# A change to a kernel

A Trainium2 kernel in raw Bass. Each change is traced through the code before it is run; then its result is given, and at the end why.

## The inputs

From the reference program:

~~~python
kernel_name = 'mk_xattn_ffn_d2_seqx_r4_db55a1'
~~~

The reference program's inputs, by name, type and shape:

~~~text
x: float32 [4, 1024, 256]
ctx_1024: float32 [4, 77, 256]
L0_xattn_Wg: float32 [256, 256]
L0_xattn_bg: float32 [256]
L0_xattn_Wo: float32 [256, 256]
L0_xattn_bo: float32 [256]
L0_ffn_W: float32 [8, 256, 256]
L0_ffn_b: float32 [8, 256]
L0_ffn_logits: float32 [8]
L0_ffn_u: float32 [8]
L1_xattn_Wq: float32 [256, 1024]
L1_xattn_Wk: float32 [256, 1024]
L1_xattn_Wv: float32 [256, 1024]
L1_xattn_Wo: float32 [1024, 256]
L1_ffn_w_gate: float32 [1024, 256]
L1_ffn_w_up: float32 [1024, 256]
L1_ffn_w_down: float32 [256, 1024]
~~~

## The kernel

This version passes the check below. Parts that the changes do not touch are left out, as marked.

~~~python
from contextlib import ExitStack
import concourse.bass as bass
from concourse import mybir
F32 = mybir.dt.float32
F32R = mybir.dt.float32r
BF16 = mybir.dt.bfloat16
U32 = mybir.dt.uint32
ALU = mybir.AluOpType
ACT = mybir.ActivationFunctionType
AX = mybir.AxisListType.X
P = 128
B, S, D = 4, 1024, 256
DC = D // P
NB = B * S // P
BPB = S // P
KEYS = 77
H, HD = 16, 64
HK = H * KEYS
NCH = -(-HK // P)
PAIRS = H // 2
BANK = 512
HEAD_GROUPS = ((0, 6), (6, 12), (12, 16))
T_GROUPS = ((0, 4), (4, 8), (8, 10))
OPS = 8
INNER = 1024
IC = INNER // P
EPS = 1e-5
MASKED = -3.0e38
MAGIC = 1.5 * 2.0 ** 23
QMAX = 127.0
CLIP = 1e-5
PADV = P - 1
def wait(eng, sem, count):
    if not (isinstance(count, int) and count <= 0):
        eng.wait_ge(sem, count)
def overlaps(j):
    return [p for p in range(PAIRS) if 2 * KEYS * p < P * (j + 1) and 2 * KEYS * (p + 1) > P * j]
def build(nc, x, cT_in, a_wg, a_bg, a_wo, a_bo, f_w, f_b, f_logits, f_u,
          b_wqT, b_wk, b_wv, b_wo, w_gateT, w_upT, w_downT, out):
    ctx = ExitStack()
    with ctx:
        def sem(name):
            return ctx.enter_context(nc.semaphore(name))
        def alloc(stack, name, shape, dt=F32):
            return stack.enter_context(nc.sbuf_tensor(name, shape, dt))
        xs = alloc(ctx, "xs", [P, NB, D])
        ident = alloc(ctx, "ident", [P, P])
# ... lines 48 to 52 left out
        meanvar = alloc(ctx, "meanvar", [P, 2, 2])
        var_eps = alloc(ctx, "var_eps", [P, 2, 1])
        rstd = alloc(ctx, "rstd", [P, 2, 1])
        shift = alloc(ctx, "shift", [P, 2, 1])
        xn = alloc(ctx, "xn", [P, 2, D])
        xT_hi = alloc(ctx, "xT_hi", [P, 2, DC, P], F32R)
        xT_lo = alloc(ctx, "xT_lo", [P, 2, DC, P], F32R)
# ... lines 60 to 71 left out
        FFN_BYTES = 3 * 2 * INNER * 2 + 3 * 2 * INNER * 4 + 2 * INNER * 6
# ... lines 73 to 90 left out
        gate_hi = alloc(pa, "gate_hi", [P, B, DC, KEYS + 1], F32R)
        gate_lo = alloc(pa, "gate_lo", [P, B, DC, KEYS + 1], F32R)
# ... lines 93 to 105 left out
        stats2 = alloc(pa, "stats2", [P, 2, 6])
        meanvar2 = alloc(pa, "meanvar2", [P, 2, 2])
        var_eps2 = alloc(pa, "var_eps2", [P, 2, 1])
        rstd2 = alloc(pa, "rstd2", [P, 2, 1])
        shift2 = alloc(pa, "shift2", [P, 2, 1])
        xn2 = alloc(pa, "xn2", [P, 2, D])
        x2T_hi = alloc(pa, "x2T_hi", [P, 2, DC, P], F32R)
        x2T_lo = alloc(pa, "x2T_lo", [P, 2, DC, P], F32R)
# ... lines 114 to 116 left out
        e0 = alloc(pa, "e0", [P, 2, KEYS])
# ... lines 118 to 131 left out
        meanvar3 = alloc(pb, "meanvar3", [P, 2, 2])
        var_eps3 = alloc(pb, "var_eps3", [P, 2, 1])
        rstd3 = alloc(pb, "rstd3", [P, 2, 1])
# ... lines 135 to 155 left out
        bank = [ctx.enter_context(nc.psum_tensor(f"bank{i}", [P, BANK], F32)) for i in range(8)]
# ... lines 157 to 164 left out
        a_stats, a_mv, a_eps, a_rstd, a_xn, a_T, a_Thi, a_Tlo, a_sc, a_nmax, a_exp, a_eT, a_eThi, a_eTlo, a_rden, a_pv = (
            sem("a_" + n) for n in ("stats", "mv", "eps", "rstd", "xn", "T", "Thi", "Tlo", "sc", "nmax", "exp", "eT",
                                    "eThi", "eTlo", "rden", "pv"))
        a_shift, f_shift = sem("a_shift"), sem("f_shift")
        f_x1, f_stats, f_mv, f_eps, f_rstd, f_xn, f_bias, f_T, f_Thi, f_Tlo, f_mm, f_x2 = (
            sem("f_" + n) for n in ("x1", "stats", "mv", "eps", "rstd", "xn", "bias", "T", "Thi", "Tlo", "mm", "x2"))
        b_stats, b_mv, b_eps, b_rstd, b_xn, b_T, b_Thi, b_Tlo, b_pv, b_x3 = (
            sem("b_" + n) for n in ("stats", "mv", "eps", "rstd", "xn", "T", "Thi", "Tlo", "pv", "x3"))
        n_stats, n_mv, n_eps, n_rstd, n_shift, n_xn, n_amax, n_c1, n_r1, n_ab = (
            sem("n_" + n) for n in ("stats", "mv", "eps", "rstd", "shift", "xn", "amax", "c1", "r1", "ab"))
# ... lines 175 to 182 left out
        c_gu = sem("c_gu")
        def pipeline(eng, step, depth, first=0, last=NB):
            start = first + depth + 2
            count = (last - start) // 2 * 2
            for t in range(first, start):
                step(t, t % 2, lambda k, t=t: first <= t - k < last)
            with eng.Fori(0, count // 2) as i:
                t = i * 2 + start
                step(t, start % 2, lambda k: True)
                step(t + 1, (start + 1) % 2, lambda k: True)
            for t in range(start + count, last + depth):
                step(t, t % 2, lambda k, t=t: first <= t - k < last)
        def stage_b(eng, step, at_batch, last_batch=True):
            def two_steps(t):
                step(t, 1, lambda k: True)
                step(t + 1, 0, lambda k: True)
# ... lines 199 to 212 left out
        def slot4(t, k):
            return slots4[(id4[0] - k) % 4]
        slots4, id4 = [0, 1, 2, 3], [0]
        def pipeline4(eng, step, depth, last=NB):
# ... lines 217 to 228 left out
        def wait_apart(eng, *needs):
            counts = [(sem_, n if isinstance(n, int) else eng.compute_val(n)) for sem_, n in needs]
            eng.wait_ge(consts, 4)
            for sem_, n in counts:
                wait(eng, sem_, n)
        T_SUM = (B - 1) * BPB + 8
        def batch_of(g):
            return g // BPB
        def block(tile, g):
            return tile[:, bass.ds(g, 1), :].rearrange("p o d -> p (o d)")
        N_GATE, N_CWO, N_K, N_V, N_M = DC, B, PAIRS, PAIRS, 2 * H
        FIRST_CWO = N_GATE
        FIRST_K = FIRST_CWO + N_CWO
        FIRST_M = FIRST_K + N_K
        FIRST_V = FIRST_M + N_M
        N_PREP = FIRST_V + N_V
        def low_parts(n):
            return min(n, FIRST_K) + min(max(n - FIRST_M, 0), N_M)
        PREP_BANKS = 7
        blk = ctx.enter_context(nc.Block())
        @blk.sync
        def _(sp):
# ... lines 251 to 254 left out
            sp.dma_start(wo0[:, :, :], a_wo.rearrange("(c p) n -> p c n", p=P)).then_inc(ld_a, 16)
            sp.dma_start(bo[:, :], a_bo.rearrange("(o n) -> o n", o=1).broadcast_to([KEYS, D])).then_inc(ld_a, 16)
            sp.dma_start(logit[:, :], f_logits.rearrange("(o n) -> o n", o=1)).then_inc(ld_pick, 16)
            sp.dma_start(uni[:, :], f_u.rearrange("(o n) -> o n", o=1)).then_inc(ld_pick, 16)
            sp.dma_start(wk[:, :, :], b_wk.rearrange("(c p) n -> p c n", p=P)).then_inc(ld_k, 16)
            sp.dma_start(wqT[:, :, :], b_wqT.rearrange("(c p) n -> p c n", p=P)).then_inc(ld_q, 16)
            xb = x.rearrange("b (g p) d -> b p g d", p=P)
            sp.dma_start(xs[:, 0:BPB, :], xb[0]).then_inc(ld_x[0], 16)
            sp.dma_start(wv[:, :, :], b_wv.rearrange("(c p) n -> p c n", p=P)).then_inc(ld_v, 16)
            sp.dma_start(wo1[:, :, :], b_wo.rearrange("(c p) n -> p c n", p=P)).then_inc(ld_wo, 16)
            for b in range(1, B):
                sp.dma_start(xs[:, b * BPB:(b + 1) * BPB, :], xb[b]).then_inc(ld_x[b], 16)
            sp.wait_ge(picked_ok, 1)
            op = sp.value_load(picked[0:1, 0:1], min_val=0, max_val=OPS - 1)
            sp.dma_start(wsel[:, :, :], f_w[bass.ds(op, 1), :, :].rearrange("o (c p) n -> p (o c) n", p=P)).then_inc(ld_sel, 16)
            sp.dma_start(bsel[:, :], f_b[bass.ds(op, 1), :].broadcast_to([P, D])).then_inc(ld_sel, 16)
            sp.wait_ge(b_sc, 3 * (B - 1) * BPB)
            for n, src in (("g", w_gateT), ("u", w_upT), ("d", w_downT)):
# ... lines 273 to 275 left out
            with sp.Fori(0, NB // 2) as i:
                for q in range(2):
                    sp.wait_ge(c_y, i * 2 + q + 1)
                    sp.dma_start(outb[bass.ds(i * 2 + q, 1), :, :].rearrange("o p d -> (o p) d"), y[:, q, :]).then_inc(st_out[q], 16)
            for q in range(2):
                sp.wait_ge(st_out[q], 16 * (NB // 2))
        @blk.gpsimd
        def _(pool):
            gp = nc.gpsimd
            gp.memset(ident[:, :], 0.0).then_inc(consts, 1)
            gp.memset(mhalf[:, :], -0.5).then_inc(consts, 1)
            gp.memset(ones[:, :], 1.0).then_inc(consts, 1)
            gp.memset(ones_b[:, :], 1.0).then_inc(consts, 1)
            pool.wait_ge(consts, 4)
            gp.affine_select(out=ident[:, :], in_=ident[:, :], compare_op=ALU.not_equal, fill=1.0, base=0,
                             pattern=[[-1, P]], channel_multiplier=1).then_inc(consts, 1)
            pool.wait_ge(consts, 5)
            gp.tensor_copy(ident_b[:, :], ident[:, :]).then_inc(consts, 1)
            def inverse_root(ready, mv, ve, rs, eps_done, done, g, par):
                wait_apart(pool, (ready, g + 1))
                gp.tensor_scalar(ve[:, par, :], mv[:, par, 1:2], EPS, 1.0, ALU.add, ALU.mult).then_inc(eps_done, 1)
                pool.wait_ge(eps_done, g + 1)
                gp.tensor_tensor(rs[:, par, :], ve[:, par, :], mhalf[:, :], ALU.pow).then_inc(done, 1)
            def norm_shift(mv, rs, sh, rstd_done, free, done, g, par):
                wait_apart(pool, (rstd_done, g + 1), (free, g - 1))
                gp.tensor_scalar(sh[:, par, :], mv[:, par, 0:1], rs[:, par, :], -1.0, ALU.mult, ALU.mult).then_inc(done, 1)
            def step_a(t, par, live):
                if live(6):
                    g = t - 6
                    pool.wait_ge(f_xn, g + 1)
                    if isinstance(g, int) and g == 0:
                        pool.wait_ge(ld_sel, 32)
                    gp.tensor_tensor(block(xs, g), block(xs, g), bsel[:, :], ALU.add).then_inc(f_bias, 1)
                if live(5):
                    inverse_root(f_mv, meanvar2, var_eps2, rstd2, f_eps, f_rstd, t - 5, (par + 1) % 2)
                    norm_shift(meanvar2, rstd2, shift2, f_rstd, f_xn, f_shift, t - 5, (par + 1) % 2)
                if live(0):
                    inverse_root(a_mv, meanvar, var_eps, rstd, a_eps, a_rstd, t, par)
                    norm_shift(meanvar, rstd, shift, a_rstd, a_xn, a_shift, t, par)
            pipeline(pool, step_a, 8)
            pool.drain().then_inc(phase, 1)
            pool.wait_ge(phase, 4)
            gp.memset(pair_vT[:, :, :], 0.0).then_inc(v_zero, 1)
            gp.memset(e[:, :, HK:NCH * P], 0.0).then_inc(e_pad, 1)
            pool.wait_ge(v_zero, 1)
            pool.wait_ge(e_pad, 1)
            def pair_values(b):
                for half in range(2):
                    rows = slice(half * HD, (half + 1) * HD)
                    at = PADV + half * KEYS
                    gp.tensor_copy(pair_vT[rows, :, at:at + KEYS],
                                   vT[rows, :, bass.ds(b, 1), :].rearrange("p c o k -> p c (o k)")).then_inc(v_pair, 1)
                    wait_apart(pool, (v_pair, 2 * b + half + 1))
            def step_b(t, par, live):
                if live(4):
                    inverse_root(n_mv, meanvar3, var_eps3, rstd3, n_eps, n_rstd, t - 4, par)
                    norm_shift(meanvar3, rstd3, shift3, n_rstd, n_ab, n_shift, t - 4, par)
                if live(0):
                    inverse_root(b_mv, meanvar, var_eps, rstd, b_eps, b_rstd, t, par)
                if live(2):
                    g, q = t - 2, par
                    for i, (h0, h1) in enumerate(HEAD_GROUPS):
                        pool.wait_ge(b_rden, 3 * g + i + 1)
                        eh = e[:, q, h0 * KEYS:h1 * KEYS].rearrange("p (h k) -> p h k", k=KEYS)
                        gp.tensor_tensor(eh, eh, rden[:, q, h0:h1].rearrange("p (h o) -> p h o", o=1).broadcast_to(
                            [P, h1 - h0, KEYS]), ALU.mult).then_inc(b_norm, 1)
                if isinstance(t, int) and t == T_SUM:
                    pool.wait_ge(w_abs, 1)
                    gp.partition_all_reduce(w_sum[:, :], abs_sum[:, :], P, bass.bass_isa.ReduceOp.add).then_inc(w_summed, 1)
            pair_values(0)
            stage_b(pool, step_b, lambda b: (pool.wait_ge(vw_mm, NCH * (b + 1)), pair_values(b + 1)), last_batch=False)
            pool.drain().then_inc(phase, 1)
            def step_c(t, par, live):
                if live(3):
                    g, q = t - 3, (par + 1) % 2
                    up = s_up[:, slot4(t, 3), :]
                    wait_apart(pool, (c_r2, g + 1), (c_hqf, g - 1))
                    gp.tensor_scalar(s_h[:, q, 0:1], r2[:, q, :], up, QMAX, ALU.mult, ALU.mult).then_inc(c_sh, 1)
                    wait_apart(pool, (c_sh, g + 1), (c_hT, 2 * (g - 1)))
                    gp.tensor_scalar(hq_f[:, q, :], h[:, q, :], s_h[:, q, 0:1], MAGIC, ALU.mult, ALU.add).then_inc(c_hqf, 1)
                    wait_apart(pool, (c_c2, g + 1), (c_y, g - 3))
                    gp.tensor_scalar(s_y[:, slot4(t, 3), :], c2[:, q, :], w_mean[:, 2:3], 1.0 / QMAX, ALU.mult,
                                     ALU.mult).then_inc(c_sy, 1)
            pipeline4(pool, step_c, 5)
        @blk.tensor
        def _(pe):
            mm = nc.tensor.matmul
            def split_mm(o, a_hi, a_lo, c_hi, c_lo, start, stop):
                mm(o, a_hi, c_hi, start=start, stop=False)
                mm(o, a_hi, c_lo, start=False, stop=False)
                return mm(o, a_lo, c_hi, start=False, stop=stop)
# ... lines 367 to 372 left out
            def free_bank():
                if n >= PREP_BANKS:
                    pe.wait_ge(prep_hi, n - PREP_BANKS + 1)
                    pe.wait_ge(prep_lo, low_parts(n - PREP_BANKS + 1))
                return bank[n % PREP_BANKS]
# ... lines 378 to 391 left out
            def project_context(w):
                nonlocal n
                for p in range(PAIRS):
                    o = free_bank()[:, 0:B * KEYS]
                    for c in range(DC):
                        last = mm(o, w[:, c, p * P:(p + 1) * P], cT[:, c, :], start=c == 0, stop=c == DC - 1)
                    last.then_inc(prep_mm, 1)
                    n += 1
# ... lines 400 to 403 left out
                rows = slice(HD * (hh % 2), HD * (hh % 2) + HD)
                pe.wait_ge(prep_hi, FIRST_K + hh // 2 + 1)
                for io in range(DC):
                    mm(free_bank()[:, 0:B * KEYS], wqT[rows, hh // 2, io * P:(io + 1) * P], kT[rows, hh // 2, :],
                       start=True, stop=True).then_inc(prep_mm, 1)
                    n += 1
            pe.wait_ge(ld_v, 16)
            project_context(wv)
            pe.wait_ge(prep_hi, N_PREP)
            pe.wait_ge(prep_lo, low_parts(N_PREP))
            pe.wait_ge(consts, 6)
            T1, SC, ET, PV, T2, FF = (bank[0], bank[6]), bank[1], bank[2], bank[3], (bank[4], bank[7]), bank[5]
            def step_a(t, par, live):
                if live(6):
                    g, q = t - 6, par
                    pe.wait_ge(f_xn, g + 1)
                    wait(pe, f_Tlo, g - 1)
                    for c in range(DC):
                        last = nc.tensor.transpose(T2[q][:, c * P:(c + 1) * P], xn2[:, q, c * P:(c + 1) * P], ident[:, :])
                    last.then_inc(f_T, 1)
                if live(3):
                    g, q = t - 3, (par + 1) % 2
                    pe.wait_ge(a_exp, g + 1)
                    wait(pe, a_eTlo, g)
                    nc.tensor.transpose(ET[0:KEYS, 0:P], e0[:, q, :], ident[:, :]).then_inc(a_eT, 1)
                if live(1):
                    g, q = t - 1, (par + 1) % 2
                    pe.wait_ge(a_xn, g + 1)
                    wait(pe, a_Tlo, g - 1)
                    for c in range(DC):
                        last = nc.tensor.transpose(T1[q][:, c * P:(c + 1) * P], xn[:, q, c * P:(c + 1) * P], ident[:, :])
                    last.then_inc(a_T, 1)
                if live(7):
                    g, q = t - 7, (par + 1) % 2
                    pe.wait_ge(f_Tlo, g + 1)
                    wait(pe, f_x2, g)
                    if isinstance(g, int) and g == 0:
                        pe.wait_ge(sel_hi, 2)
                    for c in range(DC):
                        last = split_mm(FF[:, 0:D], x2T_hi[:, q, c, :], x2T_lo[:, q, c, :], wsel_hi[:, c, :],
                                        wsel_lo[:, c, :], c == 0, c == DC - 1)
                    last.then_inc(f_mm, 1)
                if live(2):
                    g, q = t - 2, par
                    pe.wait_ge(a_Tlo, g + 1)
                    wait(pe, a_exp, g)
                    b = batch_of(g)
                    for c in range(DC):
                        last = split_mm(SC[:, 0:KEYS + 1], xT_hi[:, q, c, :], xT_lo[:, q, c, :],
                                        gate_hi[:, bass.ds(b, 1), c, :].rearrange("p o d -> p (o d)"),
                                        gate_lo[:, bass.ds(b, 1), c, :].rearrange("p o d -> p (o d)"), c == 0, c == DC - 1)
                    last.then_inc(a_sc, 1)
                if live(4):
                    g, q = t - 4, par
                    pe.wait_ge(a_eTlo, g + 1)
                    wait(pe, f_x1, g)
                    b = batch_of(g)
                    split_mm(PV[:, 0:D], e0T_hi[:, q, :], e0T_lo[:, q, :],
                             cwo_hi[:, bass.ds(b, 1), :].rearrange("p o d -> p (o d)"),
                             cwo_lo[:, bass.ds(b, 1), :].rearrange("p o d -> p (o d)"), True, True).then_inc(a_pv, 1)
            pipeline(pe, step_a, 8)
            pe.drain().then_inc(phase, 1)
            pe.wait_ge(phase, 4)
            XT, SCB, PT, OB = bank[0], bank[1:4], bank[4:7], bank[7]
            def value_out(b):
                pe.wait_ge(v_pair, 2 * b + 2)
                for j in range(NCH):
                    if j < 3:
                        wait(pe, b_pTlo, 3 * BPB * b)
                        wait(pe, b_pThi, 3 * BPB * b)
                    else:
                        pe.wait_ge(vw_hi, NCH * b + j - 2)
                        pe.wait_ge(vw_lo, NCH * b + j - 2)
# ... lines 477 to 483 left out
            def scores(g, q, b, i):
                h0, h1 = HEAD_GROUPS[i]
                w = (h1 - h0) * KEYS
                wait_apart(pe, (b_exp, 3 * g - 2 + i))
                mrow = mask_row[0:1, bass.ds(b, 1), :].broadcast_to([1, h1 - h0, KEYS])
                mm(SCB[i][:, 0:w], ones_b[0:1, :], mrow, start=True, stop=False)
                for c in range(DC):
                    ms = [m[:, bass.ds(b, 1), c, h0 * KEYS:h1 * KEYS].rearrange("p o d -> p (o d)") for m in (m_hi, m_lo)]
                    last = split_mm(SCB[i][:, 0:w], xT_hi[:, q, c, :], xT_lo[:, q, c, :], ms[0], ms[1], False, c == DC - 1)
                last.then_inc(b_sc, 1)
            def step_b(t, par, live):
                if live(2):
                    pe.wait_ge(b_Tlo, t - 1)
                    scores(t - 2, par, batch_of(t - 2), 0)
                if live(3):
                    g, q = t - 3, (par + 1) % 2
                    if isinstance(g, int) and g == 0:
                        pe.wait_ge(e_pad, 1)
                    wait(pe, b_pTlo, 3 * g)
                    for i, (j0, j1) in enumerate(T_GROUPS):
                        pe.wait_ge(b_norm, 3 * g + min(i + 2, 3))
                        for j in range(j0, j1):
                            last = nc.tensor.transpose(PT[i][:, (j - j0) * P:(j - j0 + 1) * P],
                                                       e[:, q, j * P:(j + 1) * P], ident[:, :])
                        last.then_inc(b_pT, 1)
                if live(2):
                    scores(t - 2, par, batch_of(t - 2), 1)
                    scores(t - 2, par, batch_of(t - 2), 2)
                if live(1):
                    g, q = t - 1, (par + 1) % 2
                    pe.wait_ge(b_xn, g + 1)
                    wait(pe, b_Tlo, g)
                    for c in range(DC):
                        last = nc.tensor.transpose(XT[:, c * P:(c + 1) * P], xn[:, q, c * P:(c + 1) * P], ident[:, :])
                    last.then_inc(b_T, 1)
                if live(3):
                    g = t - 3
                    wait(pe, b_x3, g)
                    for i, (j0, j1) in enumerate(T_GROUPS):
                        pe.wait_ge(b_pTlo, 3 * g + 1 + i)
                        for j in range(j0, j1):
                            last = split_mm(OB[:, 0:D], pT_hi[:, j, :], pT_lo[:, j, :], vwo_hi[:, j, :], vwo_lo[:, j, :],
                                            j == 0, j == NCH - 1)
                    last.then_inc(b_pv, 1)
# ... lines 528 to 530 left out
            XQ, GU, HT, YB = bank[0], bank[1:5], bank[5:7], bank[7]
# ... lines 532 to 535 left out
            def step_c(t, par, live):
                if live(4):
                    g, q = t - 4, par
                    for i in range(2):
# ... lines 540 to 542 left out
                        for j in range(IC // 2):
                            at = (i * IC // 2 + j) * P
                            last = nc.tensor.transpose(HT[i][:, j * P:(j + 1) * P], hq_f[:, q, at:at + P], ident[:, :])
                        last.then_inc(c_hT, 1)
                if live(1):
# ... lines 548 to 550 left out
                    for c in range(DC):
                        last = nc.tensor.transpose(XQ[:, c * P:(c + 1) * P], q_t[:, q, c * P:(c + 1) * P], ident[:, :])
                    last.then_inc(c_T, 1)
                if live(2):
# ... lines 555 to 572 left out
        def _(act):
# ... lines 574 to 582 left out
            def hi_part(n, o, src, **kw):
                act.wait_ge(prep_mm, n + 1)
                return sc.activation(o, src, ACT.Copy, **kw)
# ... lines 586 to 592 left out
            for eo in range(DC):
                act.wait_ge(prep_hi, eo + 1)
                sc.activation(gate_hi[:, :, eo, 0:KEYS], gate[:, eo, :].rearrange("p (b k) -> p b k", b=B),
                              ACT.Copy).then_inc(k_gate, 1)
            for b in range(B):
# ... lines 598 to 612 left out
            act.wait_ge(ld_sel, 32)
            sc.activation(wsel_hi[:, :, :], wsel[:, :, :], ACT.Copy).then_inc(sel_hi, 1)
            def take_hi(T_sem, bank_, dst, done, free, g, q, w):
                act.wait_ge(T_sem, g + 1)
                if free is not None:
                    wait(act, free, g - 1)
                sc.activation(dst[:, q, :, :].rearrange("p c n -> p (c n)"), bank_[:, 0:w], ACT.Copy).then_inc(done, 1)
            def normed(src, rs, sh, dst, ready, free, done, g, q):
                act.wait_ge(ready, g + 1)
                wait(act, free, g - 1)
                sc.activation(dst[:, q, :], src, ACT.Identity, scale=rs[:, q, :], bias=sh[:, q, :]).then_inc(done, 1)
            def step_a(t, par, live):
                if live(6):
                    normed(block(xs, t - 6), rstd2, shift2, xn2, f_shift, f_T, f_xn, t - 6, par)
                if live(3):
                    g, q = t - 3, (par + 1) % 2
                    act.wait_ge(a_nmax, g + 1)
                    wait(act, a_eT, g - 1)
                    wait(act, a_rden, g - 1)
                    sc.activation(e0[:, q, :], bank[1][:, 0:KEYS], ACT.Exp, bias=nmax0[:, q, :],
                                  accum_out=den0[:, q, :]).then_inc(a_exp, 1)
                if live(1):
                    normed(block(xs, t - 1), rstd, shift, xn, a_shift, a_T, a_xn, t - 1, (par + 1) % 2)
                if live(6):
                    take_hi(f_T, bank[(4, 7)[par]], x2T_hi, f_Thi, f_mm, t - 6, par, D)
                if live(3):
                    g, q = t - 3, (par + 1) % 2
                    act.wait_ge(a_eT, g + 1)
                    wait(act, a_pv, g - 1)
                    sc.activation(e0T_hi[:, q, :], bank[2][0:KEYS, 0:P], ACT.Copy).then_inc(a_eThi, 1)
                if live(1):
                    take_hi(a_T, bank[(0, 6)[(par + 1) % 2]], xT_hi, a_Thi, a_sc, t - 1, (par + 1) % 2, D)
            pipeline(act, step_a, 8)
            act.drain().then_inc(phase, 1)
            act.wait_ge(phase, 4)
            def value_hi(b):
                for j in range(NCH):
                    act.wait_ge(vw_mm, NCH * b + j + 1)
                    if j == 0:
                        wait(act, b_pv, BPB * b)
                    sc.activation(vwo_hi[:, j, :], bank[4 + j % 3][:, 0:D], ACT.Copy).then_inc(vw_hi, 1)
            def exp_group(g, q, i):
                h0, h1 = HEAD_GROUPS[i]
                act.wait_ge(b_nmax, 3 * g + i + 1)
                for hh in range(h0, h1):
                    last = sc.activation(e[:, q, hh * KEYS:(hh + 1) * KEYS], bank[1 + i][:, (hh - h0) * KEYS:(hh - h0 + 1) * KEYS],
                                         ACT.Exp, bias=nmax[:, q, hh:hh + 1], accum_out=den[:, q, hh:hh + 1])
                last.then_inc(b_exp, 1)
            def step_b(t, par, live):
                if live(5):
                    normed(block(xs, t - 5), rstd3, shift3, xn3, n_shift, n_amax, n_xn, t - 5, (par + 1) % 2)
                if live(3):
                    g = t - 3
                    wait(act, b_pv, g)
                    for i, (j0, j1) in enumerate(T_GROUPS):
                        act.wait_ge(b_pT, 3 * g + i + 1)
                        sc.activation(pT_hi[:, j0:j1, :].rearrange("p c n -> p (c n)"), bank[4 + i][:, 0:(j1 - j0) * P],
                                      ACT.Copy).then_inc(b_pThi, 1)
                if live(2):
                    wait(act, b_pT, 3 * (t - 3))
                    exp_group(t - 2, par, 0)
                    exp_group(t - 2, par, 1)
                if live(1):
                    wait(act, b_sc, 3 * (t - 2))
                    take_hi(b_T, bank[0], xT_hi, b_Thi, None, t - 1, (par + 1) % 2, D)
                if live(2):
                    exp_group(t - 2, par, 2)
# ... lines 680 to 682 left out
            def step_c(t, par, live):
# ... lines 684 to 698 left out
                if live(0):
                    g, q = t, par
                    wait(act, c_T, g - 1)
                    sc.activation(q_t[:, q, :], block(xs, g), ACT.Identity, scale=a_all[:, bass.ds(g, 1)],
                                  bias=b_all[:, bass.ds(g, 1)]).then_inc(c_qt, 1)
                    if isinstance(g, int) and g == 0:
                        act.wait_ge(w_ready, 1)
                    wait(act, c_sh, g - 3)
                    for s_, w in ((s_gate, 0), (s_up, 1)):
                        sc.activation(s_[:, slot4(t, 0), :], c1_all[:, bass.ds(g, 1)], ACT.Copy,
                                      scale=w_mean[:, w:w + 1]).then_inc(c_scales, 1)
            pipeline4(act, step_c, 5)
        @blk.vector
        def _(dve):
            v = nc.vector
            seq = [0]
            def chain(ins):
                seq[0] += 1
                ins.then_inc(dve_seq, 1)
                dve.wait_ge(dve_seq, seq[0])
            dve.wait_ge(ld_c, 16)
            v.tensor_scalar(nonzero[:, :, :], cT[:, :, :], 0.0, None, ALU.not_equal).then_inc(nz_ok, 1)
            v.memset(gate_hi[:, :, :, KEYS:KEYS + 1].bitcast(F32), 0.0)
            v.memset(gate_lo[:, :, :, KEYS:KEYS + 1].bitcast(F32), 0.0)
            dve.wait_ge(ld_pick, 32)
            chain(v.tensor_reduce(pick[:, 5, 0:1], logit[:, :], axis=AX, op=ALU.max))
            v.tensor_scalar(pick[:, 2, :], logit[:, :], pick[:, 5, 0:1], None, ALU.subtract).then_inc(pick_z, 1)
            dve.wait_ge(pick_ln, 4)
            chain(v.tensor_scalar(pick[:, 6, :], pick[:, 2, :], pick[:, 4, 1:2], None, ALU.subtract))
            chain(v.tensor_tensor(pick[:, 6, :], pick[:, 6, :], pick[:, 1, :], ALU.subtract))
            chain(v.max(pick[:, 7, :], pick[:, 6, :]))
# ... lines 730 to 734 left out
            for eo in range(DC):
                dve.wait_ge(k_gate, eo + 1)
                v.tensor_tensor(gate_lo[:, :, eo, 0:KEYS], gate[:, eo, :].rearrange("p (b k) -> p b k", b=B),
                                gate_hi[:, :, eo, 0:KEYS].bitcast(F32), ALU.subtract).then_inc(prep_lo, 1)
                n += 1
            dve.wait_ge(ld_a, 64)
            for b in range(B):
                dve.wait_ge(prep_mm, n + 1)
                v.tensor_tensor(cwo[:, :], bank[n % PREP_BANKS][0:KEYS, 0:D], bo[:, :], ALU.add).then_inc(cwo_ok, 1)
                dve.wait_ge(cwo_ok, b + 1)
                dve.wait_ge(prep_hi, n + 1)
# ... lines 746 to 758 left out
            v.tensor_tensor(wsel_lo[:, :, :], wsel[:, :, :], wsel_hi[:, :, :].bitcast(F32), ALU.subtract).then_inc(sel_hi, 1)
            def normed(dst, src, mv, rs, rstd_sem, T_sem, done, g, q):
                dve.wait_ge(rstd_sem, g + 1)
                wait(dve, T_sem, g - 1)
                return v.tensor_scalar(dst[:, q, :], src, mv[:, q, 0:1], rs[:, q, :], ALU.subtract, ALU.mult).then_inc(done, 1)
            def take_lo(hi_sem, bank_, hi, lo, done, g, q):
                dve.wait_ge(hi_sem, g + 1)
                v.tensor_tensor(lo[:, q, :, :].rearrange("p c n -> p (c n)"), bank_[:, 0:D],
                                hi[:, q, :, :].rearrange("p c n -> p (c n)").bitcast(F32), ALU.subtract).then_inc(done, 1)
            def step_a(t, par, live):
                if live(3):
                    g, q = t - 3, (par + 1) % 2
                    dve.wait_ge(a_sc, g + 1)
                    wait(dve, a_exp, g - 1)
                    v.tensor_reduce(nmax0[:, q, :], bank[1][:, 0:KEYS], axis=AX, op=ALU.max, negate=True).then_inc(a_nmax, 1)
                if live(5):
                    g, q = t - 5, (par + 1) % 2
                    dve.wait_ge(a_pv, g + 1)
                    dve.wait_ge(a_rden, g + 1)
                    v.scalar_tensor_tensor(out=block(xs, g), in0=bank[3][:, 0:D], scalar=rden0[:, q, :], in1=block(xs, g),
                                           op0=ALU.mult, op1=ALU.add).then_inc(f_x1, 1)
                if live(7):
                    g, q = t - 7, (par + 1) % 2
                    wait(dve, f_mm, g - 1)
                    take_lo(f_Thi, bank[(4, 7)[q]], x2T_hi, x2T_lo, f_Tlo, g, q)
                if live(5):
                    g, q = t - 5, (par + 1) % 2
                    wait_apart(dve, (f_x1, g + 1))
                    v.bn_stats(stats2[:, q, :], block(xs, g)).then_inc(f_stats, 1)
                if live(4):
                    g, q = t - 4, par
                    dve.wait_ge(a_eThi, g + 1)
                    wait(dve, a_pv, g - 1)
                    v.tensor_tensor(e0T_lo[:, q, :], bank[2][0:KEYS, 0:P], e0T_hi[:, q, :].bitcast(F32),
                                    ALU.subtract).then_inc(a_eTlo, 1)
                if live(2):
                    g, q = t - 2, par
                    wait(dve, a_sc, g - 1)
                    take_lo(a_Thi, bank[(0, 6)[q]], xT_hi, xT_lo, a_Tlo, g, q)
                if live(5):
                    g, q = t - 5, (par + 1) % 2
                    wait_apart(dve, (f_stats, g + 1), (f_rstd, g - 1))
                    v.bn_aggr(meanvar2[:, q, :], stats2[:, q, :]).then_inc(f_mv, 1)
                if live(0):
                    if isinstance(t, int) and t in (0, BPB):
                        for b in (0,) if t == 0 else range(1, B):
                            dve.wait_ge(ld_x[b], 16)
                    v.bn_stats(stats[:, par, :], block(xs, t)).then_inc(a_stats, 1)
                if live(8):
                    g = t - 8
                    dve.wait_ge(f_mm, g + 1)
                    dve.wait_ge(f_bias, g + 1)
                    v.tensor_tensor(block(xs, g), bank[5][:, 0:D], block(xs, g), ALU.add).then_inc(f_x2, 1)
                if live(0):
                    wait_apart(dve, (a_stats, t + 1), (a_rstd, t - 1))
                    v.bn_aggr(meanvar[:, par, :], stats[:, par, :]).then_inc(a_mv, 1)
                if live(4):
                    g, q = t - 4, par
                    dve.wait_ge(a_exp, g + 1)
                    wait(dve, f_x1, g - 1)
                    v.reciprocal(rden0[:, q, :], den0[:, q, :]).then_inc(a_rden, 1)
            pipeline(dve, step_a, 8)
            dve.drain().then_inc(phase, 1)
            dve.wait_ge(phase, 4)
            def value_lo(b):
                for j in range(NCH):
                    if j == 0:
                        wait(dve, b_pv, BPB * b)
                    dve.wait_ge(vw_hi, NCH * b + j + 1)
                    v.tensor_tensor(vwo_lo[:, j, :], bank[4 + j % 3][:, 0:D], vwo_hi[:, j, :].bitcast(F32),
                                    ALU.subtract).then_inc(vw_lo, 1)
            names = ("g", "u", "d")
            def weights(t):
                i = t - (T_SUM - 3)
                if 0 <= i < 3:
                    if i == 0:
                        dve.wait_ge(ld_ffn, 48)
                    v.tensor_reduce(abs_sum[:, i:i + 1], raw[names[i]][:, :], axis=AX, op=ALU.add, apply_absolute_value=True)
                    if i == 2:
                        v.memset(abs_sum[:, 3:4], 1.0).then_inc(w_abs, 1)
                i = t - (T_SUM + 1)
                if 0 <= i < 3:
                    if i == 0:
                        dve.wait_ge(w_summed, 1)
                        chain(v.tensor_scalar(w_mean[:, :], w_sum[:, :], 1.0 / (D * INNER), CLIP, ALU.mult, ALU.max))
                        chain(v.reciprocal(w_inv[:, :], w_mean[:, :]))
                    chain(v.tensor_scalar(wtmp[:, :], raw[names[i]][:, :], w_inv[:, i:i + 1], MAGIC, ALU.mult, ALU.add))
                    chain(v.tensor_scalar(wtmp_b[:, :], wtmp[:, :], MAGIC, 1.0, ALU.subtract, ALU.min))
                    v.tensor_scalar(wq_b[names[i]][:, :], wtmp_b[:, :], -1.0, None, ALU.max).then_inc(w_ready, 1)
            def head_max(g, q, i):
                h0, h1 = HEAD_GROUPS[i]
                dve.wait_ge(b_sc, 3 * g + i + 1)
                v.tensor_reduce(nmax[:, q, h0:h1], bank[1 + i][:, 0:(h1 - h0) * KEYS].rearrange("p (h k) -> p h k", k=KEYS),
                                axis=AX, op=ALU.max, negate=True).then_inc(b_nmax, 1)
            def head_reciprocal(g, q, i):
                h0, h1 = HEAD_GROUPS[i]
                dve.wait_ge(b_exp, 3 * g + i + 1)
                v.reciprocal(rden[:, q, h0:h1], den[:, q, h0:h1]).then_inc(b_rden, 1)
            def step_b(t, par, live):
# ... lines 858 to 865 left out
                if live(5):
                    g, q = t - 5, (par + 1) % 2
                    dve.wait_ge(n_amax, g + 1)
                    v.tensor_scalar(c1_all[:, bass.ds(g, 1)], amax[:, q, :], 1.0 / QMAX, CLIP / QMAX, ALU.mult, ALU.max).then_inc(n_c1, 1)
                if live(3):
                    g = t - 3
# ... lines 872 to 877 left out
                if live(5):
                    g, q = t - 5, (par + 1) % 2
                    wait_apart(dve, (n_c1, g + 1))
                    v.reciprocal(r1[:, q, :], c1_all[:, bass.ds(g, 1)]).then_inc(n_r1, 1)
                if live(0):
                    v.bn_stats(stats[:, par, :], block(xs, t)).then_inc(b_stats, 1)
                if live(4):
                    wait_apart(dve, (b_x3, t - 3))
                    v.bn_stats(stats3[:, par, :], block(xs, t - 4)).then_inc(n_stats, 1)
                if live(2):
                    head_max(g2, q2, 1)
                if live(0):
                    wait_apart(dve, (b_stats, t + 1), (b_rstd, t - 1))
                    v.bn_aggr(meanvar[:, par, :], stats[:, par, :]).then_inc(b_mv, 1)
                if live(2):
                    head_max(g2, q2, 2)
                if live(4):
                    wait_apart(dve, (n_stats, t - 3), (n_shift, t - 5))
                    v.bn_aggr(meanvar3[:, par, :], stats3[:, par, :]).then_inc(n_mv, 1)
                if live(2):
                    wait(dve, b_norm, 3 * (g2 - 1))
                    head_reciprocal(g2, q2, 0)
                if live(5):
                    g, q = t - 5, (par + 1) % 2
                    dve.wait_ge(n_r1, g + 1)
                    v.tensor_tensor(a_all[:, bass.ds(g, 1)], rstd3[:, q, :], r1[:, q, :], ALU.mult)
                    v.tensor_tensor(b_all[:, bass.ds(g, 1)], shift3[:, q, :], r1[:, q, :], ALU.mult).then_inc(n_ab, 1)
                if live(2):
                    head_reciprocal(g2, q2, 1)
# ... lines 907 to 914 left out
                if live(3):
                    g = t - 3
                    dve.wait_ge(b_pv, g + 1)
                    v.tensor_tensor(block(xs, g), bank[7][:, 0:D], block(xs, g), ALU.add).then_inc(b_x3, 1)
                if isinstance(t, int):
                    weights(t)
# ... lines 921 to 923 left out
            def step_c(t, par, live):
# ... lines 925 to 931 left out
                if live(1):
# ... lines 933 to 935 left out
                    v.tensor_scalar(qT[:, q, :, :].rearrange("p c n -> p (c n)"), bank[0][:, 0:D], MAGIC, MAGIC,
                                    ALU.add, ALU.subtract).then_inc(c_qT, 1)
                if live(3):
                    g, q = t - 3, (par + 1) % 2
                    dve.wait_ge(c_c2, g + 1)
                    v.reciprocal(r2[:, q, :], c2[:, q, :]).then_inc(c_r2, 1)
                if live(5):
# ... lines 943 to 947 left out
                    v.scalar_tensor_tensor(out=y[:, q, :], in0=bank[7][:, 0:D], scalar=s_y[:, slot4(t, 5), :], in1=block(xs, g),
                                           op0=ALU.mult, op1=ALU.add).then_inc(c_y, 1)
                if live(2):
                    g, q = t - 2, par
# ... lines 952 to 960 left out
def kernel(**inputs):
# ... lines 962 to 964 left out
    def arr(name):
        return np.asarray(inputs[name])
    def head_major(w):
        return w.reshape(D, HD, H).transpose(0, 2, 1).reshape(D, H * HD)
# ... lines 969 to 979 left out
    aps = [nc.dram_tensor(n, a.shape, F32, kind="ExternalInput").ap() for n, a in arrays.items()]
    out = nc.dram_tensor("out_0", (B, S, D), F32, kind="ExternalOutput").ap()
# ... lines 982 to 984 left out
~~~

## The check

Each version is built for the chip and then run in the instruction-level simulator with its race detector on. The run must end, and the outputs must be finite and agree with the reference within bounds. A version can fail by a data race, a semaphore race, a deadlock, NaN or inf, wrong values, a read of memory that it has not written, or a refusal by the build. The simulator fills memory that was never written with NaN and refuses most reads of bytes that still belong to an earlier tile.

## Change 1, to the kernel above

~~~diff
--- before.py
+++ after.py
@@ -291,8 +291,8 @@
                              pattern=[[-1, P]], channel_multiplier=1).then_inc(consts, 1)
             pool.wait_ge(consts, 5)
             gp.tensor_copy(ident_b[:, :], ident[:, :]).then_inc(consts, 1)
-            def inverse_root(ready, mv, ve, rs, eps_done, done, g, par):
-                wait_apart(pool, (ready, g + 1))
+            def inverse_root(ready, mv, ve, rs, eps_done, done, free, g, par):
+                wait_apart(pool, (ready, g + 1), *([(free, g - 1)] if free else []))
                 gp.tensor_scalar(ve[:, par, :], mv[:, par, 1:2], EPS, 1.0, ALU.add, ALU.mult).then_inc(eps_done, 1)
                 pool.wait_ge(eps_done, g + 1)
                 gp.tensor_tensor(rs[:, par, :], ve[:, par, :], mhalf[:, :], ALU.pow).then_inc(done, 1)
@@ -300,19 +300,19 @@
                 wait_apart(pool, (rstd_done, g + 1), (free, g - 1))
                 gp.tensor_scalar(sh[:, par, :], mv[:, par, 0:1], rs[:, par, :], -1.0, ALU.mult, ALU.mult).then_inc(done, 1)
             def step_a(t, par, live):
-                if live(6):
-                    g = t - 6
+                if live(7):
+                    g = t - 7
                     pool.wait_ge(f_xn, g + 1)
                     if isinstance(g, int) and g == 0:
                         pool.wait_ge(ld_sel, 32)
                     gp.tensor_tensor(block(xs, g), block(xs, g), bsel[:, :], ALU.add).then_inc(f_bias, 1)
                 if live(5):
-                    inverse_root(f_mv, meanvar2, var_eps2, rstd2, f_eps, f_rstd, t - 5, (par + 1) % 2)
+                    inverse_root(f_mv, meanvar2, var_eps2, rstd2, f_eps, f_rstd, f_xn, t - 5, (par + 1) % 2)
                     norm_shift(meanvar2, rstd2, shift2, f_rstd, f_xn, f_shift, t - 5, (par + 1) % 2)
                 if live(0):
-                    inverse_root(a_mv, meanvar, var_eps, rstd, a_eps, a_rstd, t, par)
+                    inverse_root(a_mv, meanvar, var_eps, rstd, a_eps, a_rstd, a_xn, t, par)
                     norm_shift(meanvar, rstd, shift, a_rstd, a_xn, a_shift, t, par)
-            pipeline(pool, step_a, 8)
+            pipeline(pool, step_a, 9)
             pool.drain().then_inc(phase, 1)
             pool.wait_ge(phase, 4)
             gp.memset(pair_vT[:, :, :], 0.0).then_inc(v_zero, 1)
@@ -328,10 +328,10 @@
                     wait_apart(pool, (v_pair, 2 * b + half + 1))
             def step_b(t, par, live):
                 if live(4):
-                    inverse_root(n_mv, meanvar3, var_eps3, rstd3, n_eps, n_rstd, t - 4, par)
+                    inverse_root(n_mv, meanvar3, var_eps3, rstd3, n_eps, n_rstd, None, t - 4, par)
                     norm_shift(meanvar3, rstd3, shift3, n_rstd, n_ab, n_shift, t - 4, par)
                 if live(0):
-                    inverse_root(b_mv, meanvar, var_eps, rstd, b_eps, b_rstd, t, par)
+                    inverse_root(b_mv, meanvar, var_eps, rstd, b_eps, b_rstd, None, t, par)
                 if live(2):
                     g, q = t - 2, par
                     for i, (h0, h1) in enumerate(HEAD_GROUPS):
@@ -413,19 +413,15 @@
             pe.wait_ge(prep_lo, low_parts(N_PREP))
             pe.wait_ge(consts, 6)
             T1, SC, ET, PV, T2, FF = (bank[0], bank[6]), bank[1], bank[2], bank[3], (bank[4], bank[7]), bank[5]
+            COPIES = 3
             def step_a(t, par, live):
-                if live(6):
-                    g, q = t - 6, par
+                if live(7):
+                    g, q = t - 7, (par + 1) % 2
                     pe.wait_ge(f_xn, g + 1)
                     wait(pe, f_Tlo, g - 1)
                     for c in range(DC):
                         last = nc.tensor.transpose(T2[q][:, c * P:(c + 1) * P], xn2[:, q, c * P:(c + 1) * P], ident[:, :])
                     last.then_inc(f_T, 1)
-                if live(3):
-                    g, q = t - 3, (par + 1) % 2
-                    pe.wait_ge(a_exp, g + 1)
-                    wait(pe, a_eTlo, g)
-                    nc.tensor.transpose(ET[0:KEYS, 0:P], e0[:, q, :], ident[:, :]).then_inc(a_eT, 1)
                 if live(1):
                     g, q = t - 1, (par + 1) % 2
                     pe.wait_ge(a_xn, g + 1)
@@ -433,8 +429,13 @@
                     for c in range(DC):
                         last = nc.tensor.transpose(T1[q][:, c * P:(c + 1) * P], xn[:, q, c * P:(c + 1) * P], ident[:, :])
                     last.then_inc(a_T, 1)
-                if live(7):
-                    g, q = t - 7, (par + 1) % 2
+                if live(3):
+                    g, q = t - 3, (par + 1) % 2
+                    pe.wait_ge(a_exp, g + 1)
+                    wait(pe, a_eTlo, g)
+                    nc.tensor.transpose(ET[0:KEYS, 0:P], e0[:, q, :], ident[:, :]).then_inc(a_eT, 1)
+                if live(8):
+                    g, q = t - 8, par
                     pe.wait_ge(f_Tlo, g + 1)
                     wait(pe, f_x2, g)
                     if isinstance(g, int) and g == 0:
@@ -449,9 +450,9 @@
                     wait(pe, a_exp, g)
                     b = batch_of(g)
                     for c in range(DC):
-                        last = split_mm(SC[:, 0:KEYS + 1], xT_hi[:, q, c, :], xT_lo[:, q, c, :],
-                                        gate_hi[:, bass.ds(b, 1), c, :].rearrange("p o d -> p (o d)"),
-                                        gate_lo[:, bass.ds(b, 1), c, :].rearrange("p o d -> p (o d)"), c == 0, c == DC - 1)
+                        gates = [gt[:, bass.ds(b, 1), c, :].broadcast_to([P, COPIES, KEYS + 1]) for gt in (gate_hi, gate_lo)]
+                        last = split_mm(SC[:, 0:COPIES * (KEYS + 1)], xT_hi[:, q, c, :], xT_lo[:, q, c, :],
+                                        gates[0], gates[1], c == 0, c == DC - 1)
                     last.then_inc(a_sc, 1)
                 if live(4):
                     g, q = t - 4, par
@@ -461,7 +462,7 @@
                     split_mm(PV[:, 0:D], e0T_hi[:, q, :], e0T_lo[:, q, :],
                              cwo_hi[:, bass.ds(b, 1), :].rearrange("p o d -> p (o d)"),
                              cwo_lo[:, bass.ds(b, 1), :].rearrange("p o d -> p (o d)"), True, True).then_inc(a_pv, 1)
-            pipeline(pe, step_a, 8)
+            pipeline(pe, step_a, 9)
             pe.drain().then_inc(phase, 1)
             pe.wait_ge(phase, 4)
             XT, SCB, PT, OB = bank[0], bank[1:4], bank[4:7], bank[7]
@@ -622,8 +623,10 @@
                 wait(act, free, g - 1)
                 sc.activation(dst[:, q, :], src, ACT.Identity, scale=rs[:, q, :], bias=sh[:, q, :]).then_inc(done, 1)
             def step_a(t, par, live):
-                if live(6):
-                    normed(block(xs, t - 6), rstd2, shift2, xn2, f_shift, f_T, f_xn, t - 6, par)
+                if live(7):
+                    normed(block(xs, t - 7), rstd2, shift2, xn2, f_shift, f_T, f_xn, t - 7, (par + 1) % 2)
+                if live(1):
+                    normed(block(xs, t - 1), rstd, shift, xn, a_shift, a_T, a_xn, t - 1, (par + 1) % 2)
                 if live(3):
                     g, q = t - 3, (par + 1) % 2
                     act.wait_ge(a_nmax, g + 1)
@@ -631,18 +634,16 @@
                     wait(act, a_rden, g - 1)
                     sc.activation(e0[:, q, :], bank[1][:, 0:KEYS], ACT.Exp, bias=nmax0[:, q, :],
                                   accum_out=den0[:, q, :]).then_inc(a_exp, 1)
+                if live(7):
+                    take_hi(f_T, bank[(4, 7)[(par + 1) % 2]], x2T_hi, f_Thi, f_mm, t - 7, (par + 1) % 2, D)
                 if live(1):
-                    normed(block(xs, t - 1), rstd, shift, xn, a_shift, a_T, a_xn, t - 1, (par + 1) % 2)
-                if live(6):
-                    take_hi(f_T, bank[(4, 7)[par]], x2T_hi, f_Thi, f_mm, t - 6, par, D)
+                    take_hi(a_T, bank[(0, 6)[(par + 1) % 2]], xT_hi, a_Thi, a_sc, t - 1, (par + 1) % 2, D)
                 if live(3):
                     g, q = t - 3, (par + 1) % 2
                     act.wait_ge(a_eT, g + 1)
                     wait(act, a_pv, g - 1)
                     sc.activation(e0T_hi[:, q, :], bank[2][0:KEYS, 0:P], ACT.Copy).then_inc(a_eThi, 1)
-                if live(1):
-                    take_hi(a_T, bank[(0, 6)[(par + 1) % 2]], xT_hi, a_Thi, a_sc, t - 1, (par + 1) % 2, D)
-            pipeline(act, step_a, 8)
+            pipeline(act, step_a, 9)
             act.drain().then_inc(phase, 1)
             act.wait_ge(phase, 4)
             def value_hi(b):
@@ -771,53 +772,53 @@
                     dve.wait_ge(a_sc, g + 1)
                     wait(dve, a_exp, g - 1)
                     v.tensor_reduce(nmax0[:, q, :], bank[1][:, 0:KEYS], axis=AX, op=ALU.max, negate=True).then_inc(a_nmax, 1)
+                if live(9):
+                    g = t - 9
+                    dve.wait_ge(f_mm, g + 1)
+                    dve.wait_ge(f_bias, g + 1)
+                    v.tensor_tensor(block(xs, g), bank[5][:, 0:D], block(xs, g), ALU.add).then_inc(f_x2, 1)
+                if live(8):
+                    g, q = t - 8, par
+                    wait(dve, f_mm, g - 1)
+                    take_lo(f_Thi, bank[(4, 7)[q]], x2T_hi, x2T_lo, f_Tlo, g, q)
                 if live(5):
                     g, q = t - 5, (par + 1) % 2
                     dve.wait_ge(a_pv, g + 1)
                     dve.wait_ge(a_rden, g + 1)
                     v.scalar_tensor_tensor(out=block(xs, g), in0=bank[3][:, 0:D], scalar=rden0[:, q, :], in1=block(xs, g),
                                            op0=ALU.mult, op1=ALU.add).then_inc(f_x1, 1)
-                if live(7):
-                    g, q = t - 7, (par + 1) % 2
-                    wait(dve, f_mm, g - 1)
-                    take_lo(f_Thi, bank[(4, 7)[q]], x2T_hi, x2T_lo, f_Tlo, g, q)
-                if live(5):
-                    g, q = t - 5, (par + 1) % 2
-                    wait_apart(dve, (f_x1, g + 1))
-                    v.bn_stats(stats2[:, q, :], block(xs, g)).then_inc(f_stats, 1)
+                if live(2):
+                    g, q = t - 2, par
+                    wait(dve, a_sc, g - 1)
+                    take_lo(a_Thi, bank[(0, 6)[q]], xT_hi, xT_lo, a_Tlo, g, q)
                 if live(4):
                     g, q = t - 4, par
                     dve.wait_ge(a_eThi, g + 1)
                     wait(dve, a_pv, g - 1)
                     v.tensor_tensor(e0T_lo[:, q, :], bank[2][0:KEYS, 0:P], e0T_hi[:, q, :].bitcast(F32),
                                     ALU.subtract).then_inc(a_eTlo, 1)
-                if live(2):
-                    g, q = t - 2, par
-                    wait(dve, a_sc, g - 1)
-                    take_lo(a_Thi, bank[(0, 6)[q]], xT_hi, xT_lo, a_Tlo, g, q)
                 if live(5):
                     g, q = t - 5, (par + 1) % 2
-                    wait_apart(dve, (f_stats, g + 1), (f_rstd, g - 1))
-                    v.bn_aggr(meanvar2[:, q, :], stats2[:, q, :]).then_inc(f_mv, 1)
+                    wait_apart(dve, (f_x1, g + 1))
+                    v.bn_stats(stats2[:, q, :], block(xs, g)).then_inc(f_stats, 1)
                 if live(0):
                     if isinstance(t, int) and t in (0, BPB):
                         for b in (0,) if t == 0 else range(1, B):
                             dve.wait_ge(ld_x[b], 16)
                     v.bn_stats(stats[:, par, :], block(xs, t)).then_inc(a_stats, 1)
-                if live(8):
-                    g = t - 8
-                    dve.wait_ge(f_mm, g + 1)
-                    dve.wait_ge(f_bias, g + 1)
-                    v.tensor_tensor(block(xs, g), bank[5][:, 0:D], block(xs, g), ALU.add).then_inc(f_x2, 1)
+                if live(5):
+                    g, q = t - 5, (par + 1) % 2
+                    wait_apart(dve, (f_stats, g + 1), (f_shift, g - 1))
+                    v.bn_aggr(meanvar2[:, q, :], stats2[:, q, :]).then_inc(f_mv, 1)
                 if live(0):
-                    wait_apart(dve, (a_stats, t + 1), (a_rstd, t - 1))
+                    wait_apart(dve, (a_stats, t + 1), (a_shift, t - 1))
                     v.bn_aggr(meanvar[:, par, :], stats[:, par, :]).then_inc(a_mv, 1)
                 if live(4):
                     g, q = t - 4, par
                     dve.wait_ge(a_exp, g + 1)
                     wait(dve, f_x1, g - 1)
                     v.reciprocal(rden0[:, q, :], den0[:, q, :]).then_inc(a_rden, 1)
-            pipeline(dve, step_a, 8)
+            pipeline(dve, step_a, 9)
             dve.drain().then_inc(phase, 1)
             dve.wait_ge(phase, 4)
             def value_lo(b):
~~~

### Trace

1. Hunks, in order.
- Pool: `inverse_root` takes `free` and adds a wait `(free, g - 1)`. Bias goes from offset 6 to 7, and depth from 8 to 9. The calls in `step_b` pass `None`.
- PE: T2 transpose offset 6→7 (banks 4/7), ET transpose (bank 2) moved after T1, FF 7→8 (bank 5). SC now streams `COPIES = 3` copies of the gate into `SC[:, 0:234]` (bank 1). Depth 9.
- ACT: `xn2` and `x2T_hi` 6→7. The order becomes xn2, xn, exp, x2T_hi, xT_hi, e0T_hi. Depth 9.
- DVE: final add 8→9 and x2T_lo 7→8, both moved up. Other blocks are reordered, `bn_aggr` waits on `f_shift`/`a_shift` in place of `f_rstd`/`a_rstd`, depth 9.

2. Loop split. `start = 0 + 9 + 2 = 11`, `count = (32 - 11) // 2 * 2 = 20`. So t = 0..10 is unrolled, 11..30 is looped, and 31..40 is the tail. In the loop the offsets reach t-9 = 2 at the least and t = 30 at the most, so `lambda k: True` is right. The integer-only waits fall at t = 7 (`ld_sel`), t = 8 (`sel_hi`) and t in (0, 8) for `ld_x`, all unrolled. All four engines use depth 9. The last work is x2 of block 31 at t = 40.

3. Parities. The buffer index should be the block's own parity. For t-7, `(par + 1) % 2` is used on PE and on both ACT blocks. For t-8, `par` is used on PE and DVE. At t = 11 block 4 has q = 0, bank 4, on PE and ACT; at t = 12 DVE takes it with q = 0, `bank[(4, 7)[0]]`. These agree.

4. Can the engines wait in a ring? DVE's needs in step t are: nmax(t-3) needs SC(t-3), from PE step t-1; x2(t-9) needs FF(t-9), PE t-1, and bias(t-9), Pool t-2; x2lo(t-8) needs x2T_hi(t-8), ACT t-1; x1(t-5) needs PV(t-5), PE t-1, and rden(t-5), DVE t-1; xTlo(t-2) needs xT_hi(t-2), ACT t-1; e0Tlo(t-4) needs e0T_hi(t-4), ACT t-1. The aggregates need shift2(t-7) and shift(t-2), both Pool t-2; rden(t-4) needs exp(t-4), ACT t-1. DVE therefore needs nothing from the same step of another engine.

5. ACT step t: xn2(t-7) needs shift2(t-7), Pool t-2; xn(t-1) needs shift(t-1), Pool t-1; exp(t-3) needs nmax(t-3), DVE t. Its last three need T2(t-7), T1(t-1), ET(t-3) of PE step t. PE issues these first, in the order T2, T1, ET, needing xn2, xn, exp of ACT step t, all placed before ACT's last three. ET's `wait(pe, a_eTlo, g)` needs e0Tlo(t-4), DVE t. FF(t-8), SC(t-2) and PV(t-4) need DVE t and exp(t-3). Pool's bias(t-7) needs xn2(t-7), ACT t, its first instruction; `inverse_root` on t-5 needs `f_xn` ≥ t-6, the same xn2, and `f_mv` from DVE t. Neither ACT t nor DVE t needs Pool t. The graph is acyclic.

6. First and last trips. At t = 7, xn2(0) needs `f_shift >= 1`, made at Pool t = 5; `f_T` count is -1 and is skipped by `wait`. At t = 8, FF(0) needs `f_Tlo >= 1`, produced by DVE at t = 8, which needs `f_Thi` from ACT t = 7. At t = 39, FF(31) needs `f_x2 >= 31`, given by x2(30) at DVE t = 39, which needs FF(30) from PE t = 38. The tail runs out.

7. Could a double buffer be overwritten early? xn2(g) waits `f_T >= g-1`, so T2(g-2) is done. T2(g) waits `f_Tlo >= g-1`, so x2lo(g-2), the last reader of that bank, is done. x2T_hi(g) and x2T_lo(g) wait `f_mm >= g-1`, so FF(g-2) is done. FF(g) on single bank 5 waits `f_x2 >= g`. ET(g) on single bank 2 waits for e0Tlo(g-1). SC(g) on bank 1 waits `a_exp >= g`, and exp(g-1) follows nmax(g-1). PV(g) waits `f_x1 >= g`. No bank has two engines on it unordered.

8. Statistics. rstd2(g) could be overwritten while xn2(g-2) reads it, since xn2 is now one step later; `*([(free, g - 1)] if free else [])` with `f_xn` closes precisely that. meanvar2(g) needs shift2(g-2) to have read column 0; `(f_shift, g - 1)` says so. The a-side pair is alike with `a_xn` and `a_shift`.

9. stats2: bn_stats of t-5 rewrites the slot that aggr2(t-7) read, and x2lo now belongs to block t-8. Is aggr2(t-7) finished? It precedes `a_mv` of block t-2 in DVE step t-2. DVE in step t waits `a_Thi >= t-1` in xTlo, before bn_stats2, and that follows `a_mv` of t-2. The Trainium skill's architecture of VectorE as a strict FIFO queue, together with this later completed instruction, orders the read.

10. xs: bias(g) waits `f_xn >= g+1`; bn_stats2(g) precedes `f_mv`, hence f_xn. x2(g) waits `f_bias >= g+1`. xn(g) has read raw xs before x1(g), through T1, SC, exp, PV.

11. The SC operand. `gate_hi[:, bass.ds(b, 1), c, :]` is [P, 1, 78], as the old rearrange "p o d" shows, and broadcasts to [P, 3, 78], 234 columns; the output has 234, under 512 fp32 of one bank, which the Trainium skill's PSUM page sets as the limit. Column 77 is zeroed by the DVE memsets. `mrow` already feeds a flat PSUM output from a dynamic broadcast. `start` covers all 234 columns at c == 0 and the five later products add to the same columns. Readers use `[:, 0:KEYS]`, the first copy, unchanged in value.

12. Phase end. Each engine still drains and increments `phase`; `step_b` starts after `phase` 4, with `None` leaving its earlier waits. Left-out parts of `step_b` are not touched by the diff.

13. Forecast: the offsets move together on all engines, and each lengthened lifetime has a wait. The riskiest new access is the rstd2 write against the delayed xn2 read, closed by the `f_xn` wait in `inverse_root`. What remains open is the builder's view of the float32r broadcast operand. A pass is expected.

Verdict before the run: it passes the check (chance of passing: 88 in 100).

### Result

The version passed the check.

## Why change 1 passed

A near version failed with a data race:

~~~text
RaceCondition: Single-core race (core 0)
WRITE(meanvar2) without proper synchronization with prior op READ(meanvar2) which is Pool instruction #217, but this WRITE is only synchronized with Pool instructions through #216.
Prior Instruction I-417 :  PL TensorScalarPtr wait:S[f_xn]>=26 out=[dt.float32@shift2_set+1:[[2, 128], [1, 1]]] in=[dt.float32@meanvar2_set+2:[[4, 128], [1, 1]], dt.float32@rstd2_set+1:[[2, 128], [1, 1]], -1] op0=AluOpType.mult reverse0=False op1=AluOpType.mult reverse1=False apply_transpose=False is_tensor_scalar_addr=False is_scalar_tensor_tensor=False is_tensor_tensor_scan=False negate_second_output=False  update:S[f_shift]++1
[cut]
~~~

From that version to this one:

~~~diff
--- before.py
+++ after.py
@@ -414,4 +414,5 @@
             pe.wait_ge(consts, 6)
             T1, SC, ET, PV, T2, FF = (bank[0], bank[6]), bank[1], bank[2], bank[3], (bank[4], bank[7]), bank[5]
+            COPIES = 3
             def step_a(t, par, live):
                 if live(7):
@@ -450,7 +451,7 @@
                     b = batch_of(g)
                     for c in range(DC):
-                        last = split_mm(SC[:, 0:KEYS + 1], xT_hi[:, q, c, :], xT_lo[:, q, c, :],
-                                        gate_hi[:, bass.ds(b, 1), c, :].rearrange("p o d -> p (o d)"),
-                                        gate_lo[:, bass.ds(b, 1), c, :].rearrange("p o d -> p (o d)"), c == 0, c == DC - 1)
+                        gates = [gt[:, bass.ds(b, 1), c, :].broadcast_to([P, COPIES, KEYS + 1]) for gt in (gate_hi, gate_lo)]
+                        last = split_mm(SC[:, 0:COPIES * (KEYS + 1)], xT_hi[:, q, c, :], xT_lo[:, q, c, :],
+                                        gates[0], gates[1], c == 0, c == DC - 1)
                     last.then_inc(a_sc, 1)
                 if live(4):
@@ -808,8 +809,8 @@
                 if live(5):
                     g, q = t - 5, (par + 1) % 2
-                    wait_apart(dve, (f_stats, g + 1), (f_rstd, g - 1))
+                    wait_apart(dve, (f_stats, g + 1), (f_shift, g - 1))
                     v.bn_aggr(meanvar2[:, q, :], stats2[:, q, :]).then_inc(f_mv, 1)
                 if live(0):
-                    wait_apart(dve, (a_stats, t + 1), (a_rstd, t - 1))
+                    wait_apart(dve, (a_stats, t + 1), (a_shift, t - 1))
                     v.bn_aggr(meanvar[:, par, :], stats[:, par, :]).then_inc(a_mv, 1)
                 if live(4):
~~~

The weak point is `meanvar2`. Both the old and the near code let `bn_aggr` rewrite a slot after `(f_rstd, g - 1)`. That wait covers Pool's `pow` for block g-2, but `norm_shift` reads `mv[:, par, 0:1]` afterwards.

In the kernel before the change, `take_lo` of t-7 came before `bn_aggr` of t-5 in the same DVE step. Its `f_Thi` wait reaches back through `xn2` to `f_shift` of block g-2. The change delays that block to t-8, so the cover is gone.

The near run's message names the pair: a write of `meanvar2`, and its read in Pool #217, I-417, which waits `S[f_xn]>=26`. That makes it block 27 and the write block 29, at t = 34. A wait on `f_rstd` of 28 reaches only the `pow`, matching "through #216".

Likely reason it appears no earlier: up to t = 33, `xTlo` waits `a_Thi`, which leads back to `a_shift` of t-2. Pool issues that shift after the block t-7 shift. At t = 34 `live(2)` is false.

This version waits `(f_shift, g - 1)`, the reader's own increment. The rule, from the message and the code: a rewrite must be ordered after its slot's last reader, most plainly by a wait on that reader's semaphore. On the a side, `xTlo` already covers the read on every trip, so `a_shift` adds little.

The trace in hindsight. The forecast was right. Step 8 decided it: `(f_shift, g - 1)` orders the `meanvar2` rewrite after the shift of block g-2.

Step 9 is false in the tail: "DVE in step t waits `a_Thi >= t-1` in xTlo, before bn_stats2". `bn_stats` of t-5 runs to t = 36, while xTlo is live only to t = 33, so it is absent at t = 34, 35 and 36. What closes `stats2` on every trip is `wait_apart(dve, (f_x1, g + 1))`: that increment is by this step's x1, issued on DVE after the aggregate of t-7.

Step 8 is also wrong that `rstd2` lay open without the new `free` wait: in every Pool step the bias of t-7 first runs `pool.wait_ge(f_xn, g + 1)`, which is `f_xn` ≥ t-6, before `inverse_root` of t-5 asks for the same count. The added `f_xn` wait is therefore redundant. Step 13 ranked the `rstd2` write riskiest; the near run shows `meanvar2` failing instead. Its open doubt, the float32r broadcast, is settled for the build and simulator; a chip run is not run.

To carry over. When a pipeline stage is moved a step later, check each rewrite that it ordered indirectly, including tail trips where other stages are no longer live, and see that the rewrite waits on its slot's last reader, not on an earlier instruction of that engine.
